# A change to a kernel

A Trainium2 kernel in raw Bass. Each change is traced through the code before it is run; then its result is given, and at the end why.

## The inputs

From the reference program:

~~~python
kernel_name = 'mk_rec_standalone_d1_rec_r8_a6d737'
_drawn_inputs = setup_inputs
def setup_inputs(seed: int=0):
    np.random.seed(seed)
    _w = jnp.asarray
    def _rec_inputs():
        import jax
        import jax.numpy as jnp
        _rk = jax.random.key(seed)
        r_x = -0.000112629 + 1.00026 * jax.random.normal(jax.random.fold_in(_rk, 1), (1024, 50, 300), jnp.float32)
        r_label_embedding = -1.64977e-06 + 0.999867 * jax.random.normal(jax.random.fold_in(_rk, 2), (1024, 200, 300), jnp.float32)
        return (r_x, r_label_embedding)
    r_x, r_label_embedding = _rec_inputs()
    def _L0_rec_setup():
        import jax, jax.numpy as jnp
        import numpy as np
        E, U, C, T, N, B, K = (300, 300, 4, 8, 50, 512, 200)
        P = E * (E - 1) // 2
        PAD = jnp.float32(-2 ** 32 + 1)
        def _attn_pool(x, mask, w_a, b_a, w_b):
            score = jnp.exp((x @ w_a + b_a) @ w_b)
            score = jnp.where(mask == 0, PAD, score)
            p = jax.nn.softmax(score, axis=1)
            return jnp.einsum('bne,bn->be', x, p[..., 0])
        key = jax.random.key(seed)
        ks = jax.random.split(key, 20)
        s = 0.02
        return {'x': jax.random.normal(ks[0], (B, N, E), jnp.float32), 'label_embedding': jax.random.normal(ks[1], (B, K, U), jnp.float32), 'w1': jax.random.normal(ks[2], (E, T), jnp.float32) * s, 'b1': jnp.zeros((T,), jnp.float32), 'w2': jax.random.normal(ks[3], (T, 1), jnp.float32) * s, 'w3': jax.random.normal(ks[4], (E, T), jnp.float32) * s, 'b3': jnp.zeros((T,), jnp.float32), 'w4': jax.random.normal(ks[5], (T, 1), jnp.float32) * s, 'w5': jax.random.normal(ks[6], (2 * E, E), jnp.float32) * s, 'b5': jnp.zeros((E,), jnp.float32), 'w6': jax.random.normal(ks[7], (E, E), jnp.float32) * s, 'b6': jnp.zeros((E,), jnp.float32), 'w7': jax.random.normal(ks[8], (P, E), jnp.float32) * s, 'b7': jnp.zeros((E,), jnp.float32), 'w8': jax.random.normal(ks[9], (2 * E, U), jnp.float32) * s, 'b8': jnp.zeros((U,), jnp.float32), 'v': jax.random.uniform(ks[10], (E, C), jnp.float32)}
    _L0_rec_all = _L0_rec_setup()
    _L0_rec_in = {k: v for k, v in _L0_rec_all.items() if k in ('w1', 'b1', 'w2', 'w3', 'b3', 'w4', 'w5', 'b5', 'w6', 'b6', 'w7', 'b7', 'w8', 'b8', 'v')}
    del _L0_rec_all
    return {'r_x': r_x, 'r_label_embedding': r_label_embedding, 'L0_rec_w1': _L0_rec_in['w1'], 'L0_rec_b1': _L0_rec_in['b1'], 'L0_rec_w2': _L0_rec_in['w2'], 'L0_rec_w3': _L0_rec_in['w3'], 'L0_rec_b3': _L0_rec_in['b3'], 'L0_rec_w4': _L0_rec_in['w4'], 'L0_rec_w5': _L0_rec_in['w5'], 'L0_rec_b5': _L0_rec_in['b5'], 'L0_rec_w6': _L0_rec_in['w6'], 'L0_rec_b6': _L0_rec_in['b6'], 'L0_rec_w7': _L0_rec_in['w7'], 'L0_rec_b7': _L0_rec_in['b7'], 'L0_rec_w8': _L0_rec_in['w8'], 'L0_rec_b8': _L0_rec_in['b8'], 'L0_rec_v': _L0_rec_in['v']}
def setup_inputs(seed=0):
    import zlib
    import numpy as np
    out = dict(_drawn_inputs(seed))
    spreads = {'L0_rec_b1': (0.0, 0.8),
     'L0_rec_b3': (0.0, 0.8),
     'L0_rec_b5': (0.0, 0.1),
     'L0_rec_b6': (0.0, 0.1),
     'L0_rec_b7': (0.0, 0.1),
     'L0_rec_b8': (0.0, 0.1)}
    factors = {'L0_rec_w1': 8.0, 'L0_rec_w2': 8.0, 'L0_rec_w3': 8.0, 'L0_rec_w4': 8.0}
    for name, (base, spread) in spreads.items():
        noise = np.random.default_rng([zlib.crc32(name.encode()), seed]).standard_normal(out[name].shape)
        drawn = base * np.exp(spread * noise) if base else spread * noise
        out[name] = jnp.asarray(drawn.astype(out[name].dtype))
    for name, factor in factors.items():
        out[name] = (out[name] * factor).astype(out[name].dtype)
    return out
~~~

## The kernel

This version passes the check below. Parts that the changes do not touch are left out, as marked.

~~~python
from contextlib import ExitStack
import concourse.bass as bass
import numpy as np
from concourse import mybir
F32 = mybir.dt.float32
U32 = mybir.dt.uint32
BF16 = mybir.dt.bfloat16
ALU = mybir.AluOpType
ACT = mybir.ActivationFunctionType
AX = mybir.AxisListType
P = 128
E = 300
PAD = float(-2 ** 32 + 1)
# ... lines 14 to 24 stand in the diff
        buf, first = len(kinds), 1 if k == 0 else 0
        if kind == "A":
            units.append(("A", buf, first, QUAD - first))
            units.append(("B", buf, 0, QUAD))
            if k == 0:
                units.append(("A32", buf, 0, 1))
            units.append(("A64", buf, first, QUAD - first))
            for left in ("B32", "B64", "B96", "C"):
                units.append((left, buf, 0, QUAD))
        elif kind == "B":
            units.append(("B", buf, first, QUAD - first))
            if k == 0:
                units.append(("B32", buf, 0, 1))
            units.append(("B64", buf, first, QUAD - first))
            units.append(("C", buf, 0, QUAD))
        elif kind == "D":
            units.append(("A", buf, 0, QUAD))
# ... lines 42 to 50 stand in the diff
    p = np.arange(P)
    base = {"A": p, "B": P + p, "C": 2 * P + p % 32}
    for name in LEFTS[:-1]:
        base[name] = "AB".index(name[0]) * P + (p + int(name[1:])) % P
    half = np.concatenate([np.arange(64), P + np.arange(64)])
    own = [(half, half + 64)]
    for i in range(7):
        q = p % REST
        own.append((2 * P + q, 2 * P + (q + 3 * i + 1 + p // REST) % REST))
    left, right = np.full(P, -1), np.full(P, -1)
# ... lines 61 to 66 left out
    tiles = []
    for left, buf, j0, n in UNITS:
        kind, k = KINDS[buf]
        for j in range(j0, j0 + n):
            if left == "own":
                tiles.append(own[sum(CUSTOM[:k]) + j])
            elif kind == "D":
                tiles.append((base[left], 2 * P + 32 + (p + QUAD * k + j) % 12))
            else:
                tiles.append((base[left], "AB".index(kind) * P + (p + QUAD * k + j) % P))
    return np.array([t[0] for t in tiles]), np.array([t[1] for t in tiles])
LAST_ROWS = 50
# ... lines 79 to 87 stand in the diff
    B, N, _ = x.shape
    K = label.shape[1]
    HID = w24.shape[0]
    VC = vleft.shape[1] // NT
    CHUNKS = [(c * P, min(P, E - c * P)) for c in range((E + P - 1) // P)]
    NCH = len(CHUNKS)
    NBT = B // P
    NS = 2 * NBT
    UB = P // FOLD
    M = 2 * UB
    PARTS = P // 2 // UB
    T = N // FOLD
    TT = PARTS * T
    XROWS = 2 * TT
    XSLOTS = 9
# ... lines 103 to 106 left out
    SSLOTS = 3
    CSLOTS = 4
# ... lines 109 to 113 left out
    SHIFT = FIRST_USE[KINDS.index(("A", 5))]
    BEGIN = [NU * (b // 2) + SHIFT * (b % 2) for b in range(NBT)]
    END = [p + NU for p in BEGIN]
    POS = END[-1]
    def live(p):
        return [b for b in range(NBT) if BEGIN[b] <= p < END[b]]
    def live_at(n):
# ... lines 121 to 152 stand in the diff
        a, z = DOTS[s]
        return XROWS * min(max(q + 1 - a, 0), z - a) // (z - a)
    LATER = 11
    EARLY_ROWS = 80
    LABELS_BY = {START - 1: 0}
    for q in range(START, POS):
        done = 0
        for b in range(NBT - 1):
            steps = range(END[b] + LATER, END[b + 1] + LATER if b < NBT - 2 else POS)
            share = [1 if any(a <= k < z for a, z in DOTS) else 2 for k in steps]
            rows = K if b < NBT - 2 else EARLY_ROWS
            done += rows * sum(w for k, w in zip(steps, share) if k <= q) // sum(share)
# ... lines 165 to 167 left out
    for q in range(POS, STOP):
        LABELS_BY[q] = LABELS_BY[q - 1] + LR
    FIRST_SHARED = NBT * LC - TAIL_CHUNKS
# ... lines 171 to 177 stand in the diff
    L_COUNT = [L_SLOT[:n + 1].count(L_SLOT[n]) for n in range(NBT * LC)]
    L_LOAD = []
    for n in range(NBT * LC):
        free = L_END[L_BEFORE[n]] if L_BEFORE[n] is not None else X_WIDE_DONE if n < NARROW else X_DONE
        L_LOAD.append(max(free, L_LOAD[-1] if n else free))
    def x_free(s):
        return 0 if s == 1 else DOTS[s][1] + X_FREE
# ... lines 185 to 189 left out
    with ctx:
        def sb(name, shape, dt=F32):
            return ctx.enter_context(nc.sbuf_tensor(name, shape, dt))
        def sem(name):
            return ctx.enter_context(nc.semaphore(name))
        def sems(name, n):
            return [sem(f"{name}{k}") for k in range(n)]
        stream = sb("stream", [P, max(XSLOTS * T, LSLOTS * LR) * E])
        xring = stream[:, 0:XSLOTS * T * E].rearrange("p (k t e) -> p k t e", k=XSLOTS, t=T)
        lring = stream[:, 0:LSLOTS * LR * E].rearrange("p (k r e) -> p k r e", k=LSLOTS, r=LR)
        wring = sb("wring", [P, WSLOTS, WCOLS])
        sring = sb("sring", [P, SSLOTS, 2, QUAD, P])
        cring = sb("cring", [P, CSLOTS, 2, QUAD, P])
        NAMES = ("A", "B") + LEFTS
        lefts = sb("lefts", [P, (len(NAMES) * 4 + 2) * P])
        hC = sb("hC", [P, 4, P])
# ... lines 206 to 218 stand in the diff
        headmask = sb("headmask", [P, 2])
# ... lines 220 to 228 stand in the diff
        junk = sb("junk", [P, 2, 2, E], BF16)
        absjunk = sb("absjunk", [P, 2, E], BF16)
        absum = sb("absum", [P, 3, TT])
        masked = sb("masked", [P, 3, TT])
        padv = sb("padv", [P, 1])
        tick = sb("tick", [P, 1])
        cspace = cring[:].rearrange("p s h j l -> p (s h j l)")
        w1T = cspace[0:HID, 0:2 * E + 2].rearrange("p (k e) -> p k e", k=2)
        w2sb = sb("w2sb", [HID, 2])
# ... lines 238 to 245 stand in the diff
                 for b in range(NBT)]
        A0, B0, C0 = 0, A_ROWS, A_ROWS + B_ROWS
        D0 = C0 + C_ROWS
        bank = [ctx.enter_context(nc.psum_tensor(f"bank{k}", [P, 512], F32)) for k in range(8)]
        acc, pooled, side = bank[0:4], bank[4:6], bank[6:8]
        setup_in = sem("setup_in")
        v_in = sem("v_in")
        w_in = sem("w_in")
        consts = sem("consts")
        vconsts = sem("vconsts")
        set_mm = sem("set_mm")
        u_ready = sem("u_ready")
        g_ready = sem("g_ready")
        x_in = sems("x_in", XSLOTS)
        l_in = sems("l_in", LSLOTS)
        s_in = sems("s_in", SSLOTS)
# ... lines 262 to 264 left out
        dots_done = sem("dots_done")
        abs_done = sem("abs_done")
        exp_done = sem("exp_done")
        link = sem("link")
        max_done = sem("max_done")
        prob_raw = sem("prob_raw")
        den_done = sem("den_done")
        wts_done = sem("wts_done")
        x_used = sem("x_used")
        pool_out = sem("pool_out")
# ... lines 275 to 280 stand in the diff
        c_ready = sem("c_ready")
        c_used = sem("c_used")
        w7_ready = sem("w7_ready")
        f7_out = sem("f7_out")
        out8_ready = sem("out8_ready")
        l_used = sem("l_used")
        l_product = sem("l_product")
        l_summed = sem("l_summed")
# ... lines 289 to 292 left out
        maxi = [small[:, k, :, 3 * TT:3 * TT + PARTS] for k in range(3)]
        maxo = [small[:, k, :, 3 * TT + PARTS:3 * TT + 2 * PARTS] for k in range(3)]
        part = [small[:, k, :, 3 * TT + 2 * PARTS:3 * TT + 3 * PARTS] for k in range(3)]
        by_part = lambda a: a.rearrange("p h (j t) -> p h j t", t=T)
        x_v = x.rearrange("(s b) (f t) e -> s (b f) t e", b=UB, f=FOLD)
        label_v = label.rearrange("(m p) (c r) e -> m p c r e", p=P, r=LR)
        out_v = out.rearrange("(m p) k -> m p k", p=P)
        def left_at(name, b):
# ... lines 301 to 306 stand in the diff
            def rows_in(dst, src, s):
# ... lines 308 to 317 stand in the diff
                else:
                    sp.wait_ge(x_used, WIDE if n < NARROW else NS)
                sp.dma_start(lring[:, L_SLOT[n]], label_v[n // LC, :, n % LC]).then_inc(l_in[L_SLOT[n]], 16)
            def turned(b, row, pitch, rows, tiles):
                return bass.AP(hrows[b].tensor, row * P, [[P, rows], [pitch * P, tiles], [1, P]])
            def left_load(b):
                if b >= 4:
                    sp.wait_ge(c_ready, END[b - 4])
                sp.wait_ge(a_stored[b], 16 * 2)
                for name in ("A32", "A64"):
                    row = A0 + int(name[1:])
                    sp.dma_start(left_of(name, b), hrows[b][row:row + P]).then_inc(lefta_in[b], 16)
                sp.wait_ge(bc_stored[b], 16 * 4)
                for name in ("B32", "B64", "B96"):
                    row = B0 + int(name[1:])
                    sp.dma_start(left_of(name, b), hrows[b][row:row + P]).then_inc(leftb_in[b], 16)
                four = bass.AP(hrows[b].tensor, C0 * P, [[0, 4], [P, 32], [1, P]])
                sp.dma_start(left_of("C", b), four).then_inc(leftb_in[b], 16)
            def s_load(n):
                kind, own = KINDS[n % BUFS]
                s = s_in[n % SSLOTS]
                for b in live_at(n):
                    tiles = sring[:, n % SSLOTS, b % 2]
                    sp.wait_ge(a_stored[b], 16 * 2)
                    if kind != "A":
                        sp.wait_ge(bc_stored[b], 16 * 4)
                    if kind == "D":
                        sp.wait_ge(d_stored[b], 16 * 2)
                    if kind in ("A", "B", "D"):
                        row = {"A": A0, "B": B0, "D": D0}[kind] + QUAD * own
# ... lines 348 to 381 stand in the diff
                if q == 0:
                    s_load(0)
# ... lines 384 to 390 stand in the diff
                if 0 <= q < POS:
                    for n in BUFFERS:
# ... lines 393 to 399 stand in the diff
                    l_load(n)
        @block.gpsimd
        def _(pool):
            ki = [0]
            def step(ins):
                ki[0] += 1
                ins.then_inc(consts, 1)
# ... lines 407 to 410 left out
            def again(b, row, src, s):
                n = src.shape[0]
                times, rest = (P + n - 1) // n, (P + n - 1) % n
                dst = bass.AP(hrows[b].tensor, row * P, [[P, n], [n * P, times], [1, P]])
                pool.dma_start(dst, src.unsqueeze(1).to_broadcast([n, times, P])).then_inc(s, 16)
                row += n * times
                pool.dma_start(hrows[b][row:row + rest], src[0:rest]).then_inc(s, 16)
            def rows_out(b):
                pool.wait_ge(h_ready, b + 1)
                hB = left_of("B", b)
                pool.dma_start(hrows[b][B0:B0 + P], hB).then_inc(bc_stored[b], 16)
                pool.dma_start(hrows[b][B0 + P:B0 + B_ROWS], hB[0:B_ROWS - P]).then_inc(bc_stored[b], 16)
                again(b, C0, hC[0:REST, b % 4, :], bc_stored[b])
                again(b, D0, hC[32:REST, b % 4, :], d_stored[b])
            def scores_out(m):
                ends = [max(n for n in range((m + 1) * LC) if SHARED[n] == kind) for kind in set(SHARED[:(m + 1) * LC])]
                for n in ends:
# ... lines 428 to 434 stand in the diff
            for b in range(2):
                pool.wait_ge(out_stored[b], 16 * (NBT // 2))
        @block.tensor
        def _(pe):
            ops = [0]
            def side_bank():
                ops[0] += 1
                if ops[0] > 2:
                    pe.wait_ge(side_ev, ops[0] - 2)
                return side[(ops[0] - 1) % 2]
            def turn(src):
                dst = side_bank()
                for c, (o, n) in enumerate(CHUNKS):
                    mm = pe.transpose(dst[0:n, c * P:(c + 1) * P], src[:, o:o + n], ident[:])
                mm.then_inc(side_mm, 1)
            def pool_rows(s):
# ... lines 451 to 453 left out
                dst = pooled[s % 2]
                for t in range(T):
                    for j in range(PARTS):
                        pe.matmul(dst[j * M:(j + 1) * M, 0:E], wts[:, j * T + t].rearrange("p h b -> p (h b)"),
                                  xring[:, X_SLOT[s * PARTS + j], t, :], start=(t == 0), stop=(t == T - 1))
                for j in range(PARTS):
                    mm = pe.matmul(dst[j * M:(j + 1) * M, E:E + 2], both[:].rearrange("p h b -> p (h b)"),
                                   part[s % 3][:, :, j], start=True, stop=True)
# ... lines 462 to 488 stand in the diff
                for b in live(p):
                    if p == BEGIN[b] and b >= 4:
# ... lines 491 to 496 left out
                for j in range(n):
                    t = UNIT_TILE[p % NU] + j
                    rows = P if p % NU != SHORT else LAST_ROWS
                    w = wring[0:rows, n_block % WSLOTS, (t - first) * E:(t - first + 1) * E]
                    for b in live(p):
                        mm = pe.matmul(acc[b % 4][:, 0:E], cring[0:rows, p % CSLOTS, b % 2, j0 + j, :], w,
                                       start=(p == BEGIN[b] and j == 0), stop=(p == END[b] - 1 and j == n - 1))
                mm.then_inc(c_used, 1)
# ... lines 505 to 516 stand in the diff
                pe.matmul(side[hd][:, 0:E + 1], w2bc[:, hd, :], w1T[:, hd, :],
                          start=True, stop=True).then_inc(set_mm, 1)
            pe.wait_ge(consts, 2)
            pe.wait_ge(u_ready, 2)
            pe.wait_ge(vconsts, 6)
            for q in range(START, STOP):
                if 0 <= q < POS:
                    unit(q)
                for s in at(POOL, q):
# ... lines 526 to 536 stand in the diff
                for b in ended(OUT8, q):
                    out8_all(b)
        @block.scalar
        def _(act):
            ops = [0]
            def side_bank():
                ops[0] += 1
                act.wait_ge(side_mm, ops[0])
                return side[(ops[0] - 1) % 2]
            def cp(dst, src):
                return nc.scalar.activation(dst, src, ACT.Copy)
            def biased(dst, src, col):
                return nc.scalar.activation(dst, src, ACT.Identity, bias=col)
            def absolute(s, r):
                n, k = s * PARTS + r // T, s * TT + r
                if r % T == 0:
                    act.wait_ge(x_in[X_SLOT[n]], 16 * X_COUNT[n])
# ... lines 554 to 557 left out
            def exps(s):
                act.wait_ge(dots_done, TT * (s + 1))
                for hd in range(2):
                    ins = nc.scalar.activation(expo[s % 3][:, hd, :], dots[s % 3][:, hd, :], ACT.Exp,
                                               bias=ubc[:, hd, E:E + 1])
                ins.then_inc(exp_done, 1)
# ... lines 564 to 571 left out
            def pools_turned(s):
                src, b = side_bank(), s % 2 * (P // 2)
                for c, (_, n) in enumerate(CHUNKS):
                    ins = cp(poolT[0:n, c, :, b:b + P // 2].rearrange("p h (j u) -> p h j u", u=UB),
# ... lines 576 to 603 stand in the diff
                    act.wait_ge(*released((b - 3) * LC - 1))
                cp(out8[:, b % 4, :], src[:, 0:E]).then_inc(side_ev, 1)
                act.wait_ge(side_ev, ops[0])
                act.sem_inc(out8_ready, 1)
            def w7_load(n):
                k = BLOCKS[n][1]
                a, z = UNIT_TILE[k * WUNITS] * E, UNIT_TILE[min((k + 1) * WUNITS, NU)] * E
# ... lines 611 to 613 left out
            def w7_scale(p):
# ... lines 615 to 618 left out
                for t in range(UNIT_TILE[u], UNIT_TILE[u + 1] - folded(p)):
                    w = wring[:, n % WSLOTS, (t - first) * E:(t - first + 1) * E]
                    ins = nc.scalar.activation(w, w, ACT.Copy, scale=gcol[:, t:t + 1])
                ins.then_inc(w7_ready, 1)
            def sums(n):
                m, q0 = n // LC, n % LC * LR
                act.wait_ge(l_product, released(n)[1])
                for k in range(LR):
                    row = lring[:, L_SLOT[n], k, :]
                    ins = nc.scalar.activation(row, row, ACT.Copy, accum_out=score[:, m % 2, q0 + k:q0 + k + 1])
                ins.then_inc(l_summed, 1)
# ... lines 630 to 632 left out
            for q in range(START, STOP):
                for s in range(NS):
                    for r in range((x_rows(s, q - 1) + 1) // 2, (x_rows(s, q) + 1) // 2):
                        absolute(s, r)
                for s in at(EXP, q):
# ... lines 638 to 643 stand in the diff
                    if q + AHEAD < POS:
                        w7_scale(q + AHEAD)
                for s in at(POOL_OUT, q):
# ... lines 647 to 653 left out
                    for p in range(AHEAD):
                        w7_scale(p)
# ... lines 656 to 674 stand in the diff
            for hd in range(2):
                dve.wait_ge(set_mm, hd + 1)
                nc.vector.tensor_copy(ubc[:, hd, :], side[hd][:, 0:E + 1]).then_inc(u_ready, 1)
# ... lines 678 to 680 left out
            nc.vector.tensor_reduce(gcol[:], vp.rearrange("p (t c) -> p t c", c=VC), AX.X, ALU.add).then_inc(g_ready, 1)
            dve.wait_ge(u_ready, 2)
            dve.wait_ge(consts, 2)
            nc.vector.tensor_reduce(onehot[:], ident[:].rearrange("p (u f) -> p u f", f=FOLD), AX.X,
                                    ALU.add).then_inc(vconsts, 1)
            nc.vector.tensor_reduce(headmask[:], ident[:].rearrange("p (j h u) -> p h j u", h=2, u=UB), AX.XY,
# ... lines 687 to 693 stand in the diff
                n, k = s * PARTS + c, s * TT + r // 2
                if t == 0 and hd == 0:
                    dve.wait_ge(x_in[X_SLOT[n]], 16 * X_COUNT[n])
                if r % 2 == 0 and k >= 2:
                    dve.wait_ge(dots_done, k - 1)
                ins = nc.vector.scalar_tensor_tensor(
                    out=junk[:, k % 2, r % 2, :], in0=xring[:, X_SLOT[n], t, :], scalar=1.0,
                    in1=ubc[:, hd, 0:E], op0=ALU.mult, op1=ALU.mult, accum_out=dots[s % 3][:, hd, c * T + t:c * T + t + 1])
                if r % 2 == 1:
                    ins.then_inc(dots_done, 1)
            LINKS = 3 + 2 * len(ROUNDS)
            def linked(ins, n, j):
                ins.then_inc(link, 1)
# ... lines 707 to 709 left out
            def maxima(n):
# ... lines 711 to 715 left out
                for hd in range(2):
                    ins = nc.vector.copy_predicated(expo[k][:, hd, :], masked[:, k, :].bitcast(U32),
# ... lines 718 to 727 left out
            def weights(n):
                k = n % 3
                dve.wait_ge(prob_raw, n + 1)
                if n >= 1:
                    dve.wait_ge(x_used, n)
# ... lines 733 to 736 left out
            def denominators(n):
                dve.wait_ge(x_used, n + 1)
                nc.vector.scalar_tensor_tensor(
                    out=denjunk[:], in0=pooled[n % 2][:, E:E + 2], scalar=1.0, in1=headmask[:], op0=ALU.mult,
                    op1=ALU.mult, accum_out=den[:, n % 2, 0:1]).then_inc(den_done, 1)
                dve.wait_ge(den_done, 2 * n + 1)
# ... lines 743 to 749 stand in the diff
                left, buf, j0, n = UNITS[p % NU]
                nb = p // NU * BUFS + buf
                tiles = live(p)
                rows = P if p % NU != SHORT else LAST_ROWS
                for b in tiles:
                    if p == BEGIN[b]:
                        dve.wait_ge(h_ready, b + 1)
                    if p == BEGIN[b] + 2:
                        dve.wait_ge(lefta_in[b], 16 * 2)
# ... lines 759 to 766 stand in the diff
                    b, whole = tiles[0], n - folded(p)
                    cut = lambda ring, k, j, m: ring[0:rows, k, b % 2, j:j + m, :]
                    one = left_of(left, b)[0:rows] if left != "own" else None
                    for j in range(j0 + whole, j0 + n):
# ... lines 771 to 792 stand in the diff
                if k == 0:
                    dve.wait_ge(out8_ready, m + 1)
# ... lines 795 to 798 left out
                if SHARED[n]:
                    if r == 0:
                        rows = lring[:, L_SLOT[n]]
# ... lines 802 to 805 left out
                ins = nc.vector.scalar_tensor_tensor(
                    out=row_in, in0=row_in, scalar=1.0, in1=out8[:, m % 4, :], op0=ALU.mult, op1=ALU.mult,
                    accum_out=score[:, m % 2, k:k + 1])
                if r == LR - 1:
                    ins.then_inc(l_used, 1)
# ... lines 811 to 824 left out
def kernel(**inputs):
# ... lines 826 to 828 left out
    par = lambda name: given["L0_rec_" + name]
    left, right = tile_rows()
# ... lines 831 to 843 left out
    rows = -(-x.shape[1] // FOLD) * FOLD
    padded_x = np.zeros((x.shape[0], rows, x.shape[2]), x.dtype)
    padded_x[:, :x.shape[1]] = x
    arrays = {
        "x": padded_x,
        "label": given["r_label_embedding"],
# ... lines 850 to 856 stand in the diff
        "w7p": by_row(par("w7"), pair),
        "vleft": by_row(par("v"), left),
        "vright": by_row(par("v"), right),
    }
    arrays = {f"in_{name}": np.ascontiguousarray(a) for name, a in arrays.items()}
    nc = bacc.Bacc("TRN2", target_bir_lowering=False, num_devices=1)
    args = [nc.dram_tensor(name, a.shape, mybir.dt.from_np(a.dtype), kind="ExternalInput").ap()
            for name, a in arrays.items()]
    users, labels = given["r_label_embedding"].shape[:2]
    args.append(nc.dram_tensor("scores", (users, labels), F32, kind="ExternalOutput").ap())
# ... lines 867 to 869 left out
~~~

## The check

Each version is built for the chip and then run in the instruction-level simulator with its race detector on. The run must end, and the outputs must be finite and agree with the reference within bounds. A version can fail by a data race, a semaphore race, a deadlock, NaN or inf, wrong values, a read of memory that it has not written, or a refusal by the build. The simulator fills memory that was never written with NaN and refuses most reads of bytes that still belong to an earlier tile.

## Change 1, to the kernel above

~~~diff
--- before.py
+++ after.py
@@ -14,11 +14,12 @@
 REST = E - 2 * P
 FOLD = 8
 QUAD = 4
-CUSTOM = (4, 4, 1)
-NA, NB, ND = 8, 8, 3
+CUSTOM = (2, 2, 2, 2, 1)
+NB = 8
 LEFTS = ("A32", "A64", "B32", "B64", "B96", "C")
 ORDER = (("A", 0), ("A", 1), ("D", 0), ("A", 2), ("own", 0), ("A", 3), ("D", 1), ("A", 4), ("own", 1), ("A", 5),
-         ("D", 2), ("A", 6), ("own", 2), ("A", 7)) + tuple(("B", k) for k in range(NB))
+         ("D", 2), ("A", 6), ("own", 2), ("A", 7), ("own", 3), ("B", 0), ("B", 1), ("own", 4)) + tuple(
+             ("B", k) for k in range(2, NB))
 def unit_table():
     units, kinds = [], []
     for kind, k in ORDER:
@@ -42,9 +43,6 @@
             units.append(("B", buf, 0, QUAD))
         else:
             units.append(("own", buf, 0, CUSTOM[k]))
-            kinds.append(("own right", k))
-            kinds.append(("own left", k))
-            continue
         kinds.append((kind, k))
     return units, kinds
 def tile_rows():
@@ -79,9 +77,9 @@
 UNITS, KINDS = unit_table()
 BUFS = len(KINDS)
 NU = len(UNITS)
-SHORT = next(k for k, u in enumerate(UNITS) if KINDS[u[1]] == ("own right", 2))
-FIRST_USE = [min(k for k, u in enumerate(UNITS) if u[1] == b or u[0] == "own" and u[1] == b - 1) for b in range(BUFS)]
-LAST_USE = [max(k for k, u in enumerate(UNITS) if u[1] == b or u[0] == "own" and u[1] == b - 1) for b in range(BUFS)]
+SHORT = next(k for k, u in enumerate(UNITS) if KINDS[u[1]] == ("own", 4))
+FIRST_USE = [min(k for k, u in enumerate(UNITS) if u[1] == b) for b in range(BUFS)]
+LAST_USE = [max(k for k, u in enumerate(UNITS) if u[1] == b) for b in range(BUFS)]
 NT = sum(u[3] for u in UNITS)
 UNIT_TILE = [sum(u[3] for u in UNITS[:k]) for k in range(NU + 1)]
 def rec_kernel(nc, x, label, w13, w24, w5, w6t, w8, bcols, b8, w7p, vleft, vright, out):
@@ -121,32 +119,33 @@
         return live(NU * (n // BUFS) + FIRST_USE[n % BUFS])
     def folded(p):
         n = UNITS[p % NU][3]
-        return 0 if len(live(p)) == 2 or n == 1 else min(2, n - 1) if p < NU else 1
+        return 0 if len(live(p)) == 2 or n == 1 else min(2, n - 1)
     BLOCKS = [(c, k) for c in range(-(-POS // NU)) for k in range(NWB) if c * NU + k * WUNITS < POS]
     FROM = [c * NU + k * WUNITS for c, k in BLOCKS]
     LAST = [min(c * NU + min((k + 1) * WUNITS, NU), POS) - 1 for c, k in BLOCKS]
     BLOCK_OF = [n for n in range(len(BLOCKS)) for _ in range(FROM[n], LAST[n] + 1)]
     BUFFERS = [n for n in range(BUFS * len(set(c for c, _ in BLOCKS))) if
                NU * (n // BUFS) + LAST_USE[n % BUFS] < POS]
-    DOTS = [(-34, -27), (-27, -20), (-20, -6), (-6, 14), (14, 32), (32, 50), (50, 60), (60, 70), (70, 80), (80, 92),
-            (103, 117), (126, 140), (149, 163), (172, 186), (195, 209), (218, 232)]
+    DOTS = [(-34, -27), (-27, -20), (-20, -4), (0, 18), (18, 34), (34, 50), (50, 60), (60, 70), (70, 80), (80, 92),
+            (105, 119), (128, 142), (151, 165), (174, 188), (197, 211), (220, 234)]
     START = DOTS[0][0]
     ROWS = [(t // T, t % T, hd) for t in range(TT) for hd in range(2)]
     WIDE = 10
     X_SLOT = [n % XSLOTS if n < WIDE * PARTS else XSLOTS - PARTS + n % PARTS for n in range(NS * PARTS)]
     X_BEFORE = [max([k for k in range(n) if X_SLOT[k] == X_SLOT[n]], default=None) for n in range(NS * PARTS)]
     X_COUNT = [X_SLOT[:n + 1].count(X_SLOT[n]) for n in range(NS * PARTS)]
-    EXP, MAX, SOFT, WEIGH, POOL, DEN, POOL_OUT, TURN, MIX = range(9)
-    LATE = (0, 1, 1, 2, 3, 8, 8, 9, 12)
-    HEAD = {0: (0, 2, 3, 3, 3, 6, 7, 7, 0), 1: (0, 1, 1, 2, 2, 6, 6, 6, 7)}
-    X_FREE = 7
-    STORED = 5
+    EXP, MAX, SOFT, WEIGH, POOL, DEN, POOL_OUT, TURN, TURN_OUT, MIX, MIX_OUT, HTURN, H_OUT = range(13)
+    LATE = (0, 1, 1, 2, 3, 8, 8, 9, 10, 12, 13, 14, 15)
+    HEAD = {0: (0, 2, 3, 3, 3, 6, 7, 7, 8, 0, 0, 0, 0), 1: (0, 1, 1, 2, 2, 6, 6, 6, 7, 7, 7, 7, 7)}
+    X_FREE = 5
+    L_FREE = 8
+    STORED = 7
     F7_OUT, F7_TURN, OUT8 = 1, 2, 4
     W68 = -23
     def at(event, q):
         return [s for s in range(NS) if DOTS[s][1] - 1 + HEAD.get(s, LATE)[event] == q]
-    def mixed(q):
-        return [s // 2 for s in at(MIX, q) if s % 2 == 1]
+    def whole(event, q):
+        return [s // 2 for s in at(event, q) if s % 2 == 1]
     def ended(back, q):
         return [b for b in range(NBT) if END[b] - 1 + back == q]
     def x_rows(s, q):
@@ -171,7 +170,7 @@
     SHARED = [n >= FIRST_SHARED and n % 5 != 4 and n < NBT * LC - 1 for n in range(NBT * LC)]
     L_END = [min(q for q in LABELS_BY if LABELS_BY[q] >= (n + 1) * LR) for n in range(NBT * LC)]
     NARROW = LSLOTS - 6
-    X_WIDE_DONE, X_DONE = DOTS[WIDE - 1][1] + X_FREE, DOTS[NS - 1][1] + X_FREE
+    X_WIDE_DONE, X_DONE = DOTS[WIDE - 1][1] + L_FREE, DOTS[NS - 1][1] + L_FREE
     L_WIDE = next(n for n in range(2 * NARROW, NBT * LC, NARROW) if L_END[n - 1 - NARROW] >= X_DONE - 1)
     L_SLOT = [n % NARROW if n < L_WIDE else (n - L_WIDE + NARROW) % LSLOTS for n in range(NBT * LC)]
     L_BEFORE = [max([k for k in range(n) if L_SLOT[k] == L_SLOT[n]], default=None) for n in range(NBT * LC)]
@@ -206,13 +205,15 @@
         poolT = sb("poolT", [P, NCH, 2, P])
         flat = sb("flat", [P, 2, E])
         flat7 = sb("flat7", [P, E])
-        f7T = sb("f7T", [P, NCH, P])
+        f7T = sb("f7T", [P, 2, P])
+        hflat = sb("hflat", [P, E])
         wts = sb("wts", [P, TT, 2, UB])
         out8 = sb("out8", [P, 4, E])
         score = sb("score", [P, 2, K])
         w5sb = sb("w5sb", [P, 2 * NCH, E])
-        w68 = sb("w68", [P, NCH, E])
-        w8b = sb("w8b", [P, NCH, E])
+        w68 = sb("w68", [P, 2, E])
+        w8b = sb("w8b", [P, 2, E])
+        wlast = sb("wlast", [P, E])
         ubc = sb("ubc", [P, 2, E + 1])
         onehot = sb("onehot", [P, UB])
         both = sb("both", [P, 2, UB])
@@ -220,9 +221,8 @@
         den = sb("den", [P, 2, 2])
         denjunk = sb("denjunk", [P, 2])
         ident = sb("ident", [P, P])
-        ones = sb("ones", [1, P])
         b8row = sb("b8row", [1, E])
-        brow = sb("brow", [1, E])
+        lastone = sb("lastone", [1, REST + 1])
         bcol = sb("bcol", [P, 3, NCH])
         gcol = sb("gcol", [P, NT])
         small = sb("small", [P, 3, 2, 3 * TT + 3 * PARTS])
@@ -238,8 +238,8 @@
         w2bc = sb("w2bc", [HID, 2, P])
         scratch = wring[:].rearrange("p s c -> p (s c)")
         vl, vr, vp = (scratch[:, k * NT * VC:(k + 1) * NT * VC] for k in range(3))
-        w6T, w8a = (scratch[:, 3 * NT * VC + k * NCH * E:3 * NT * VC + (k + 1) * NCH * E].rearrange(
-            "p (c e) -> p c e", e=E) for k in range(2))
+        w8a, w6T = (scratch[:, 3 * NT * VC + k * NCH * E:3 * NT * VC + k * NCH * E + NCH * (E + k)].rearrange(
+            "p (c e) -> p c e", c=NCH) for k in range(2))
         A_ROWS, B_ROWS = P + 64, P + 96
         C_ROWS, D_ROWS = P + REST - 1, P + 11
         hrows = [nc.dram_tensor(f"hrows{b}", [A_ROWS + B_ROWS + C_ROWS + D_ROWS, P], F32, kind="Internal").ap()
@@ -275,6 +275,8 @@
         side_mm = sem("side_mm")
         side_ev = sem("side_ev")
         h_ready = sem("h_ready")
+        h_rows = sem("h_rows")
+        a_ready = sem("a_ready")
         a_stored = sems("a_stored", NBT)
         bc_stored = sems("bc_stored", NBT)
         d_stored = sems("d_stored", NBT)
@@ -301,6 +303,10 @@
             return (NAMES.index(name) * 4 + b % 2 * 2 + b // 2 % 2) * P
         def left_of(name, b):
             return lefts[:, left_at(name, b):left_at(name, b) + P]
+        def x_load(queue, n):
+            if X_BEFORE[n] is not None:
+                queue.wait_ge(x_used, X_BEFORE[n] // PARTS + 1)
+            queue.dma_start(xring[:, X_SLOT[n]], x_v[n]).then_inc(x_in[X_SLOT[n]], 16)
         block = ctx.enter_context(nc.Block())
         @block.sync
         def _(sp):
@@ -308,10 +314,6 @@
                 full = E // P
                 sp.dma_start(dst[:, 0:full, :], src[0:full * P, :].rearrange("(c p) n -> p c n", p=P)).then_inc(s, 16)
                 sp.dma_start(dst[0:E - full * P, full, :], src[full * P:E, :]).then_inc(s, 16)
-            def x_load(n):
-                if X_BEFORE[n] is not None:
-                    sp.wait_ge(x_used, X_BEFORE[n] // PARTS + 1)
-                sp.dma_start(xring[:, X_SLOT[n]], x_v[n]).then_inc(x_in[X_SLOT[n]], 16)
             def l_load(n):
                 if L_BEFORE[n] is not None:
                     sp.wait_ge(*released(L_BEFORE[n]))
@@ -348,34 +350,36 @@
                         src = bass.AP(hrows[b].tensor, row * P, [[P, P], [1, QUAD * P]])
                         sp.dma_start(tiles.rearrange("p j l -> p (j l)"), src).then_inc(s, 16)
                         continue
-                    left = kind == "own left"
-                    if own < 2:
-                        j0 = 1 - own
+                    for side in range(2):
+                        j0, n = 2 * side, CUSTOM[own]
+                        if own == 4:
+                            for r in range(4):
+                                row = C0 + 40 + r + (0 if side else 3)
+                                src = bass.AP(hrows[b].tensor, row * P, [[0 if side else 3 * P, 7], [1, P]])
+                                sp.dma_start(tiles[7 * r:7 * r + 7, j0, :], src).then_inc(s, 16)
+                            row = C0 + (0 if side else 22)
+                            sp.dma_start(tiles[28:LAST_ROWS, j0, :], hrows[b][row:row + 22]).then_inc(s, 16)
+                            continue
                         if own == 0:
-                            half = 0 if left else 64
-                            sp.dma_start(tiles[0:64, 0, :], hrows[b][A0 + half:A0 + half + 64]).then_inc(s, 16)
-                            sp.dma_start(tiles[64:P, 0, :], hrows[b][B0 + half:B0 + half + 64]).then_inc(s, 16)
-                        i0, ni = (0, 3) if own == 0 else (3, 4)
+                            half = 0 if side else 64
+                            sp.dma_start(tiles[0:64, j0, :], hrows[b][A0 + half:A0 + half + 64]).then_inc(s, 16)
+                            sp.dma_start(tiles[64:P, j0, :], hrows[b][B0 + half:B0 + half + 64]).then_inc(s, 16)
+                            j0, n = j0 + 1, 1
+                        i0 = max(0, 2 * own - 1)
                         for k, (r0, r1) in enumerate(((0, REST), (REST, 2 * REST), (2 * REST, P))):
-                            src = turned(b, C0, 0, r1 - r0, ni) if left else turned(b, C0 + 3 * i0 + 1 + k, 3, r1 - r0, ni)
-                            sp.dma_start(tiles[r0:r1, j0:j0 + ni, :], src).then_inc(s, 16)
-                    else:
-                        for r in range(4):
-                            pitch = 0 if left else 3 * P
-                            row = C0 + 40 + r + (0 if left else 3)
-                            src = bass.AP(hrows[b].tensor, row * P, [[pitch, 7], [1, P]])
-                            sp.dma_start(tiles[7 * r:7 * r + 7, 0, :], src).then_inc(s, 16)
-                        row = C0 + (0 if left else 22)
-                        sp.dma_start(tiles[28:LAST_ROWS, 0, :], hrows[b][row:row + 22]).then_inc(s, 16)
+                            src = turned(b, C0, 0, r1 - r0, n) if side else turned(b, C0 + 3 * i0 + 1 + k, 3, r1 - r0, n)
+                            sp.dma_start(tiles[r0:r1, j0:j0 + n, :], src).then_inc(s, 16)
             sp.dma_start(w1T, w13.rearrange("h (k e) -> h k e", k=2)).then_inc(setup_in, 16)
             sp.dma_start(w2sb[:], w24).then_inc(setup_in, 16)
             for n in range(XSLOTS):
-                x_load(n)
+                x_load(sp, n)
             rows_in(w5sb[:, 0:NCH], w5[0:E, :], w_in)
             rows_in(w5sb[:, NCH:2 * NCH], w5[E:2 * E, :], w_in)
             rows_in(w6T, w6t, w_in)
             rows_in(w8a, w8[0:E, :], w_in)
-            rows_in(w8b, w8[E:2 * E, :], w_in)
+            sp.dma_start(w8b[:], w8[E:E + 2 * P, :].rearrange("(c p) n -> p c n", p=P)).then_inc(w_in, 16)
+            sp.wait_ge(vconsts, 7)
+            sp.dma_start(wlast[64:64 + REST, :], w8[E + 2 * P:2 * E, :]).then_inc(w_in, 16)
             sp.dma_start(b8row[:], b8.rearrange("(o e) -> o e", o=1)).then_inc(w_in, 16)
             sp.dma_start(bcol[:].rearrange("p k c -> p (k c)"), bcols).then_inc(w_in, 16)
             for q in range(START, STOP):
@@ -384,7 +388,8 @@
                     left_load(0)
                     s_load(1)
                 for n in [n for n in range(XSLOTS, NS * PARTS) if x_free(X_BEFORE[n] // PARTS) == q]:
-                    x_load(n)
+                    if X_BEFORE[n] < 2 * PARTS:
+                        x_load(sp, n)
                 if q == 0:
                     for n in range(2, SSLOTS):
                         s_load(n)
@@ -393,7 +398,7 @@
                         if NU * (n // BUFS) + LAST_USE[n % BUFS] == q and n + SSLOTS in BUFFERS:
                             sp.wait_ge(c_ready, q + 1)
                             s_load(n + SSLOTS)
-                    for b in mixed(q - STORED):
+                    for b in whole(H_OUT, q - STORED):
                         if b >= 1:
                             left_load(b)
                 for n in [n for n in range(NBT * LC) if L_LOAD[n] == q]:
@@ -428,7 +433,7 @@
                     pool.wait_ge(*released(n))
                 pool.dma_start(out_v[m], score[:, m % 2, :]).then_inc(out_stored[m % 2], 16)
             for q in range(START, STOP + 1):
-                for b in mixed(q):
+                for b in whole(H_OUT, q):
                     rows_out(b)
                 for m in [m for m in range(NBT) if L_END[(m + 1) * LC - 1] + 1 == q]:
                     scores_out(m)
@@ -462,27 +467,24 @@
                 mm.then_inc(x_used, 1)
             def mix(b):
                 pe.wait_ge(side_ev, ops[0])
+                dst = side_bank()
+                for q in range(2 * NCH):
+                    nk = CHUNKS[q % NCH][1]
+                    mm = pe.matmul(dst[:, 0:E], poolT[0:nk, q % NCH, q // NCH, :], w5sb[0:nk, q, :],
+                                   start=(q == 0), stop=(q == 2 * NCH - 1))
+                mm.then_inc(side_mm, 1)
+            def fold_w8():
+                pe.wait_ge(w_in, 16 * 12)
+                pe.wait_ge(vconsts, 7)
                 for o, n in CHUNKS:
                     dst = side_bank()
-                    for q in range(2 * NCH):
-                        nk = CHUNKS[q % NCH][1]
-                        mm = pe.matmul(dst[0:n, 0:P], w5sb[0:nk, q, o:o + n], poolT[0:nk, q % NCH, q // NCH, :],
-                                       start=(q == 0), stop=(q == 2 * NCH - 1))
-                    mm.then_inc(side_mm, 1)
-            def fold_w8():
-                pe.wait_ge(w_in, 16 * 12)
-                for o, n in CHUNKS:
-                    dst = side_bank()
+                    if o + n == E:
+                        n += 1
+                        pe.matmul(dst[0:n, 0:E], lastone[:], b8row[:], start=True, stop=False)
                     for c, (_, nk) in enumerate(CHUNKS):
                         mm = pe.matmul(dst[0:n, 0:E], w6T[0:nk, c, o:o + n], w8a[0:nk, c, :],
-                                       start=(c == 0), stop=(c == NCH - 1))
+                                       start=(c == 0 and n <= P and o + n <= E), stop=(c == NCH - 1))
                     mm.then_inc(side_mm, 1)
-                dst = side_bank()
-                pe.matmul(dst[0:1, 0:E], ones[:, 0:1], b8row[:], start=True, stop=False)
-                for c, (_, nk) in enumerate(CHUNKS):
-                    mm = pe.matmul(dst[0:1, 0:E], bcol[0:nk, 1, c:c + 1], w8a[0:nk, c, :],
-                                   start=False, stop=(c == NCH - 1))
-                mm.then_inc(side_mm, 1)
             def unit(p):
                 _, _, j0, n = UNITS[p % NU]
                 n_block = BLOCK_OF[p]
@@ -505,12 +507,12 @@
             def out8_all(b):
                 pe.wait_ge(side_ev, ops[0])
                 dst = side_bank()
-                pe.matmul(dst[:, 0:E], ones[:], brow[:], start=True, stop=False)
-                for c, h in enumerate((left_of("A", b), left_of("B", b), hC[0:REST, b % 4, :])):
-                    pe.matmul(dst[:, 0:E], h, w68[0:CHUNKS[c][1], c, :], start=False, stop=False)
-                for c, (_, n) in enumerate(CHUNKS):
-                    mm = pe.matmul(dst[:, 0:E], f7T[0:n, c, :], w8b[0:n, c, :], start=False, stop=(c == NCH - 1))
-                mm.then_inc(side_mm, 1)
+                pe.matmul(dst[:, 0:E], left_of("A", b), w68[:, 0, :], start=True, stop=False)
+                pe.matmul(dst[:, 0:E], left_of("B", b), w68[:, 1, :], start=False, stop=False)
+                for c in range(2):
+                    pe.matmul(dst[:, 0:E], f7T[:, c, :], w8b[:, c, :], start=False, stop=False)
+                pe.matmul(dst[:, 0:E], hC[0:64 + REST, b % 4, :], wlast[0:64 + REST, :],
+                          start=False, stop=True).then_inc(side_mm, 1)
             pe.wait_ge(setup_in, 32)
             pe.wait_ge(vconsts, 3)
             for hd in range(2):
@@ -526,11 +528,14 @@
                     pool_rows(s)
                 if q == W68:
                     fold_w8()
-                for b in mixed(q):
-                    mix(b)
                 for s in at(TURN, q):
                     pe.wait_ge(pool_out, s + 1)
                     turn(flat[:, s % 2, :])
+                for b in whole(MIX, q):
+                    mix(b)
+                for b in whole(HTURN, q):
+                    pe.wait_ge(side_ev, ops[0])
+                    turn(hflat[:])
                 for b in ended(F7_TURN, q):
                     pe.wait_ge(f7_out, b + 1)
                     turn(flat7[:])
@@ -576,28 +581,28 @@
                              src[0:n, c * P:(c + 1) * P].rearrange("p (j h u) -> p h j u", h=2, u=UB))
                 ins.then_inc(side_ev, 1)
             def features_out(b):
-                for c, (_, n) in enumerate(CHUNKS):
-                    src = side_bank()
-                    dst = hC[0:n, b % 4, :] if c == 2 else left_of("AB"[c], b)
-                    biased(dst, src[0:n, 0:P], bcol[0:n, 0, c:c + 1]).then_inc(side_ev, 1)
-                    if c == 0:
-                        act.wait_ge(side_ev, ops[0])
-                        hA = left_of("A", b)
-                        act.dma_start(hrows[b][A0:A0 + P], hA).then_inc(a_stored[b], 16)
-                        act.dma_start(hrows[b][A0 + P:A0 + A_ROWS], hA[0:A_ROWS - P]).then_inc(a_stored[b], 16)
+                src = side_bank()
+                act.wait_ge(h_rows, 1)
+                hA = left_of("A", b)
+                biased(hA, src[:, 0:P], bcol[:, 0, 0:1]).then_inc(a_ready, 1)
+                act.wait_ge(a_ready, b + 1)
+                act.dma_start(hrows[b][A0:A0 + P], hA).then_inc(a_stored[b], 16)
+                act.dma_start(hrows[b][A0 + P:A0 + A_ROWS], hA[0:A_ROWS - P]).then_inc(a_stored[b], 16)
+                biased(left_of("B", b), src[:, P:2 * P], bcol[:, 0, 1:2])
+                biased(hC[0:REST, b % 4, :], src[0:REST, 2 * P:3 * P], bcol[0:REST, 0, 2:3]).then_inc(side_ev, 1)
                 act.wait_ge(side_ev, ops[0])
                 act.sem_inc(h_ready, 1)
             def folded_out():
+                act.wait_ge(vconsts, 7)
                 for c, (_, n) in enumerate(CHUNKS):
                     src = side_bank()
-                    cp(w68[0:n, c, :], src[0:n, 0:E]).then_inc(side_ev, 1)
+                    dst = wlast[0:n + 1, :] if c == 2 else w68[:, c, :]
+                    cp(dst, src[0:n + 1 if c == 2 else n, 0:E]).then_inc(side_ev, 1)
+            def f7_turned(b):
                 src = side_bank()
-                cp(brow[:], src[0:1, 0:E]).then_inc(side_ev, 1)
-            def f7_turned():
-                src = side_bank()
-                for c, (_, n) in enumerate(CHUNKS):
-                    ins = biased(f7T[0:n, c, :], src[0:n, c * P:(c + 1) * P], bcol[0:n, 2, c:c + 1])
-                ins.then_inc(side_ev, 1)
+                for c in range(2):
+                    biased(f7T[:, c, :], src[:, c * P:(c + 1) * P], bcol[:, 2, c:c + 1])
+                biased(hC[64:64 + REST, b % 4, :], src[0:REST, 2 * P:3 * P], bcol[0:REST, 2, 2:3]).then_inc(side_ev, 1)
             def out8_done(b):
                 src = side_bank()
                 if b >= 4:
@@ -638,6 +643,9 @@
                     exps(s)
                 for s in at(SOFT, q):
                     softexp(s)
+                for n in [n for n in range(XSLOTS, NS * PARTS) if x_free(X_BEFORE[n] // PARTS) == q]:
+                    if X_BEFORE[n] >= 2 * PARTS:
+                        x_load(act, n)
                 if 0 <= q < POS:
                     if q in FROM and FROM.index(q) + 2 < len(BLOCKS):
                         w7_load(FROM.index(q) + 2)
@@ -656,19 +664,21 @@
                 for b in ended(F7_OUT, q):
                     act.wait_ge(c_used, END[b])
                     cp(flat7[:], acc[b % 4][:, 0:E]).then_inc(f7_out, 1)
-                for s in at(TURN, q - 1):
+                for s in at(TURN_OUT, q):
                     pools_turned(s)
+                for b in whole(MIX_OUT, q):
+                    cp(hflat[:], side_bank()[:, 0:E]).then_inc(side_ev, 1)
+                for b in whole(H_OUT, q):
+                    features_out(b)
                 for b in ended(F7_TURN, q - 1):
-                    f7_turned()
+                    f7_turned(b)
                 for b in ended(OUT8, q - 1):
                     out8_done(b)
-                for b in mixed(q):
-                    features_out(b)
                 for n in [n for n in range(FIRST_SHARED, NBT * LC) if SHARED[n] and L_END[n] == q]:
                     sums(n)
         @block.vector
         def _(dve):
-            nc.vector.memset(ones[:], 1.0).then_inc(vconsts, 1)
+            nc.vector.memset(lastone[:], 1.0).then_inc(vconsts, 1)
             nc.vector.memset(padv[:], PAD).then_inc(vconsts, 1)
             dve.wait_ge(setup_in, 32)
             nc.vector.tensor_copy(w2bc[:], w2sb[:].unsqueeze(2).to_broadcast([HID, 2, P])).then_inc(vconsts, 1)
@@ -687,7 +697,10 @@
                                     ALU.add).then_inc(vconsts, 1)
             dve.wait_ge(vconsts, 5)
             nc.vector.tensor_copy(both[:], onehot[:].unsqueeze(1).to_broadcast([P, 2, UB])).then_inc(vconsts, 1)
-            dve.wait_ge(vconsts, 6)
+            nc.vector.memset(lastone[:, 0:REST], 0.0)
+            nc.vector.memset(wlast[32:64, :], 0.0).then_inc(vconsts, 1)
+            nc.vector.memset(hC[32:64], 1.0).then_inc(h_rows, 1)
+            dve.wait_ge(vconsts, 7)
             dve.wait_ge(g_ready, 2)
             def score_row(s, r):
                 c, t, hd = ROWS[r]
@@ -743,7 +756,7 @@
                 nc.vector.reciprocal(den[:, n % 2, 1:2], den[:, n % 2, 0:1]).then_inc(den_done, 1)
             def loads_of(n):
                 kind, k = KINDS[n % BUFS]
-                return len(live_at(n)) * ((5, 3, 5)[k] if kind.startswith("own") else 1)
+                return len(live_at(n)) * ((10, 6, 6, 6, 10)[k] if kind == "own" else 1)
             def landed(n):
                 return sum(loads_of(k) for k in range(n % SSLOTS, n + 1, SSLOTS))
             def products(p):
@@ -759,8 +772,6 @@
                     if p == BEGIN[b] + 4 - b % 2:
                         dve.wait_ge(leftb_in[b], 16 * 4)
                 dve.wait_ge(s_in[nb % SSLOTS], 16 * landed(nb))
-                if left == "own":
-                    dve.wait_ge(s_in[(nb + 1) % SSLOTS], 16 * landed(nb + 1))
                 if p >= CSLOTS:
                     dve.wait_ge(c_used, p - CSLOTS + 1)
                 if len(tiles) == 1:
@@ -771,22 +782,22 @@
                         t = UNIT_TILE[p % NU] + j - j0
                         nc.vector.scalar_tensor_tensor(
                             out=cut(cring, p % CSLOTS, j, 1)[:, 0],
-                            in0=one if one is not None else cut(sring, (nb + 1) % SSLOTS, j, 1)[:, 0],
+                            in0=one if one is not None else cut(sring, nb % SSLOTS, j + 2, 1)[:, 0],
                             scalar=gcol[0:rows, t:t + 1], in1=cut(sring, nb % SSLOTS, j, 1)[:, 0],
                             op0=ALU.mult, op1=ALU.mult)
                     in0 = (one.unsqueeze(1).to_broadcast([rows, whole, P]) if one is not None
-                           else cut(sring, (nb + 1) % SSLOTS, j0, whole))
+                           else cut(sring, nb % SSLOTS, 2, whole))
                     nc.vector.tensor_tensor(cut(cring, p % CSLOTS, j0, whole), in0, cut(sring, nb % SSLOTS, j0, whole),
                                             ALU.mult).then_inc(c_ready, 1)
                     return
-                cut = lambda ring, k: ring[0:rows, k, :, j0:j0 + n, :]
+                cut = lambda ring, k, j: ring[0:rows, k, :, j:j + n, :]
                 if left == "own":
-                    in0 = cut(sring, (nb + 1) % SSLOTS)
+                    in0 = cut(sring, nb % SSLOTS, 2)
                 else:
                     even, odd = (left_at(left, b) for b in sorted(tiles, key=lambda b: b % 2))
                     two = lefts[:, even:even + 2 * (odd - even)].rearrange("p (h l) -> p h l", h=2)[:, :, 0:P]
                     in0 = two.unsqueeze(2).to_broadcast([P, 2, n, P])
-                nc.vector.tensor_tensor(cut(cring, p % CSLOTS), in0, cut(sring, nb % SSLOTS),
+                nc.vector.tensor_tensor(cut(cring, p % CSLOTS, j0), in0, cut(sring, nb % SSLOTS, j0),
                                         ALU.mult).then_inc(c_ready, 1)
             def label_row(m, k):
                 n, r = m * LC + k // LR, k % LR
@@ -850,7 +861,7 @@
         "w13": np.concatenate([par("w1").T, par("b1")[:, None], par("w3").T, par("b3")[:, None]], 1),
         "w24": np.concatenate([par("w2"), par("w4")], 1),
         "w5": par("w5"),
-        "w6t": par("w6").T,
+        "w6t": np.concatenate([par("w6").T, par("b6")[:, None]], 1),
         "w8": par("w8"),
         "bcols": np.concatenate([cols(par("b5")), cols(par("b6")), cols(par("b7"))], 1),
         "b8": par("b8"),
~~~

### Trace

1. Hunks in the diff's order.
 - `CUSTOM` becomes (2,2,2,2,1). `ORDER` holds five "own" entries, each with one buffer instead of two; `SHORT`, `FIRST_USE` and `LAST_USE` follow.
 - `folded`, `DOTS`, the event tables, `X_FREE`, `L_FREE` and `STORED` are retimed, and `mixed` becomes `whole`.
 - `f7T`, `w68`, `w8b` shrink; `hflat`, `wlast`, `lastone` are new; `w6T` gets 301 columns.
 - New semaphores `h_rows`, `a_ready`; `x_load` is shared by SP and ACT.
 - `s_load` is rewritten for own buffers; the `w_in` DMAs change.
 - PE `mix`, `fold_w8`, `out8_all` and ACT `features_out`, `folded_out`, `f7_turned` change, with new side-bank steps.
 - DVE gets new memsets; `products` reads left tiles from the same slot at `j + 2`; `w6t` gains b6.

2. Counts. A0 gives 8 units, seven other A buffers 7 each, D 2 each, own 1 each, B0 4, other B 3 each: NU = 57+6+5+25 = 93. BUFS = 24. SHIFT is the first unit of A5: 8+7+2+7+1+7+2+7+1 = 42. With NBT = 8, BEGIN = 0, 42, 93, 135, 186, 228, 279, 321 and POS = 414.

3. Does `w_in` still reach 16*12? w5 gives 4 DMAs, w6T 2, w8a 2, w8b 1, wlast 1, b8row 1, bcol 1: 12. SP first waits `vconsts` 7, which DVE reaches using `setup_in`, issued earlier by SP, and the setup constants. The printed SP stream issues no v load. Nothing printed makes a cycle.

4. Bias folding. Chunk 2 has o = 256 and n = 45. The K=1 matmul from `lastone` starts the bank with only column 44 nonzero, so b8 lands in row 44. The c==0 matmul then has `o + n <= E` false (301), so start is False and it adds. Row 44 receives b6·w8a + b8. Chunks 0 and 1 start normally. `scratch` is needed up to 3*351*4 + 900 + 903 = 6015 columns against 6012 before; WCOLS stands in left-out lines, and growth is three columns.

5. Is every row of the last `out8` matmul (K = 108) written? `hC` rows 0..43 come from features, 44..63 from the memset to 1.0, 64..107 from `f7_turned`. `wlast` rows 0..44 come from `folded_out`, 45..63 are zero, 64..107 are DMA'd. ACT waits `h_rows` 1 before features and `vconsts` 7 before `wlast`; PE gets both through `side_ev`. Starts 32 and 64 are quadrant starts. Closed.

6. Do the side banks stay in step? PE order within a step is TURN, MIX, HTURN, F7_TURN, OUT8; ACT's is TURN_OUT, MIX_OUT, H_OUT, f7, out8. For s = 1, TURN is at -15 and MIX, HTURN, H_OUT all at -14. PE's MIX waits for `side_ev` 5 (fold 3 plus two turns), and HTURN waits for 6 from MIX_OUT. For s = 9, MIX 103, MIX_OUT 104, HTURN 105, H_OUT 106, after out8 of batch 0 at 97. Last, s = 15 has H_OUT 248, before BEGIN 321. In order.

7. x loads. Tiles 9..12 load at -22 and 13..16 at 0, on SP. Tile 17 loads on ACT at q = 1, waiting `x_used` 3 from POOL at -2. Tiles 44..47 load at 124 for DOTS starting 128. Each slot's next load follows `x_used`, so the two issuing queues do not overlap on a slot.

8. Own load counts. Own 0: two sides times (2+3) = 10. Own 1 to 3: 2*3 = 6. Own 4: 2*(4+1) = 10. `loads_of` gives (10,6,6,6,10) per live batch. Agreed.

9. Where do the own tiles go? In `s_load(n)`, `s = s_in[n % SSLOTS]` is taken once, but `for b in live_at(n):` recomputes `tiles = sring[:, n % SSLOTS, b % 2]` on every trip. The new body assigns `j0, n = 2 * side, CUSTOM[own]`, and for own 0 `j0, n = j0 + 1, 1`. The parameter `n` is thus replaced before a second live batch. Does a second trip exist, and does the slot differ?
 - own 0 is buffer 4, slot 1; n is left as 1, slot 1. Harmless.
 - own 1 is buffer 8, slot 2; n is left as 2, slot 2. Harmless.
 - own 2 is buffer 12, slot 0; n is left as 2, slot 2. Different.
 - own 3 is buffer 14, slot 2; n = 2. Harmless.
 - own 4 is buffer 17, slot 2; n = 1, slot 1. Different.
 BUFS = 24 is a multiple of 3, so later passes repeat this.

10. Own 2 in the first pass. Its unit is p = 42+7+2+7 = 58, with batches 0 and 1 both live. Trip b = 0 writes slot 0, half 0. Trip b = 1 writes slot 2, half 1, and increments `s_in[0]`. `s_load(12)` is issued at q = 48, the last use of buffer 9, after `c_ready` 49.

11. Who uses slot 2, half 1 then? Buffer 11 (A6) belongs to slot 2. It was issued at q = 41, after own 1's last use, and its b = 1 load goes to exactly that half, incrementing `s_in[2]`. DVE reads it in units 51..57. SP waits on neither `s_in[2]` nor `c_ready` 58 before the stray DMAs. `c_ready` 49 only shows that units through 48 are done. So the own-2 writes are unordered with A6's DMA write and with DVE's reads. The Trainium skill's DMA page says that two DMAs are not ordered without a completion wait, even on one queue.

12. Effect on values. DVE's unit 58 reads `sring` slot 0 for both halves. Half 1 still holds A5's tiles for batch 1, so batch 1 gets stale factors. The count on `s_in[0]` is nevertheless met, so nothing hangs. Own 4 repeats the fault into slot 1.

13. Forecast. The setup, side-bank, bias and x-load changes close. The overwritten `n` is certain at build time and makes unordered DMA writes into a slot still being filled or read. Wrong values would also follow, but the race detector should meet the overlap around step 48 before any output is compared. A data race is expected first.

Verdict before the run: it fails with a data race (chance of passing: 4 in 100).

### Result

The version failed with a data race.

~~~text
RaceCondition: Single-core race (core 0)
WRITE(sring) without proper synchronization with prior op WRITE(sring) that updates s_in2 to 160, but this WRITE only waited on s_in2 >= 128. Both are SDMA packets (numbered per (queue, engine) ring, over the whole run, in the order their producers registered them): prior is packets on HWDGE queue of SP (qSPDynamicHW) engines 0,1,2,3,4,5,6,7,8,9,10,11,12,13,14,15 (#71 on engine 0); current is packets on HWDGE queue of SP (qSPDynamicHW) engines 0,1,2,3,4,5,6,7,8,9,10 (#78 on engine 0): the two DMAs spray these bytes over their engines differently (or the simulator does not know which engine mov [cut]
Prior Instruction I-170 :  SP DMACopy wait:S[a_stored1]>=32 out=[dt.float32@sring_set+2560:[[3072, 128], [1, 512]]] in=[dt.float32@hrows1_set+3072:[[128, 128], [1, 512]]] queue=qSPDynamicHW mode=Copy oob_is_err=True cce_op=AluOpType.bypass single_packet=False ant_dge_precooked=True  update:S[s_in2]+=16
Current Instruction I-182 :  SP DMACopy wait:S[bc_stored1]>=64 out=[dt.float32@sring_set+2560:[[3072, 44], [128, 2], [1, 128]]] in=[dt.float32@hrows1_set+54528:[[128, 44], [384, 2], [1, 128]]] queue=qSPDynamicHW mode=Copy oob_is_err=True cce_op=AluOpType.bypass single_packet=False ant_dge_precooked=True  update:S[s_in0]+=16
~~~

## Trying a fix

Steps 9 to 11 found this. Offset 2560 is `sring` slot 2, half 1; source 54528 is row C0+10, own 2. I-170 is A6's load bringing `s_in2` to 160. Own 4 has the same slip. The tile count needs its own name, leaving `n` as buffer index.

~~~diff
--- before.py
+++ after.py
@@ -352,5 +352,5 @@
                         continue
                     for side in range(2):
-                        j0, n = 2 * side, CUSTOM[own]
+                        j0, ni = 2 * side, CUSTOM[own]
                         if own == 4:
                             for r in range(4):
@@ -365,9 +365,9 @@
                             sp.dma_start(tiles[0:64, j0, :], hrows[b][A0 + half:A0 + half + 64]).then_inc(s, 16)
                             sp.dma_start(tiles[64:P, j0, :], hrows[b][B0 + half:B0 + half + 64]).then_inc(s, 16)
-                            j0, n = j0 + 1, 1
+                            j0, ni = j0 + 1, 1
                         i0 = max(0, 2 * own - 1)
                         for k, (r0, r1) in enumerate(((0, REST), (REST, 2 * REST), (2 * REST, P))):
-                            src = turned(b, C0, 0, r1 - r0, n) if side else turned(b, C0 + 3 * i0 + 1 + k, 3, r1 - r0, n)
-                            sp.dma_start(tiles[r0:r1, j0:j0 + n, :], src).then_inc(s, 16)
+                            src = turned(b, C0, 0, r1 - r0, ni) if side else turned(b, C0 + 3 * i0 + 1 + k, 3, r1 - r0, ni)
+                            sp.dma_start(tiles[r0:r1, j0:j0 + ni, :], src).then_inc(s, 16)
             sp.dma_start(w1T, w13.rearrange("h (k e) -> h k e", k=2)).then_inc(setup_in, 16)
             sp.dma_start(w2sb[:], w24).then_inc(setup_in, 16)
~~~

With `ni` for the tile count, both live batches address the slot of buffer `n`, the one that `s_in[n % SSLOTS]` and the `c_ready` wait protect. DMA counts, tile counts and space stay the same, so `loads_of` still agrees. The race stopped the run near step 48, so later retimed parts, such as x loads from ACT, label loads and `hC` reuse, have not been exercised. They look closed from the printed lines, and a hidden second fault is the main risk. Chance of passing: 82 in 100.

The patched version passed the check.

The pass confirms that own loads built from the kept `n` meet the checks in the simulator, and that no second fault showed behind the race; the patched version was not run on a chip. The patch cures the fault: it corrects the slot address and adds no wait. It gives up no overlap and no part of the change. Own 4 is mended by the same first line; no run tested that line alone. The text before the run counted the x loads from ACT among the parts not exercised, which holds only for the later ones: tile 17 loads on ACT at q = 1 and DVE reads it for the dots of steps 18 to 33, before the race near step 48.

## Why change 1 failed

The rule is that of the code: a name from which each trip of a loop recomputes an address must still hold the intended value on every trip. Before the change, `i0, ni = (0, 3) if own == 0 else (3, 4)` kept the count under another name, so both trips used the slot whose last use the `c_ready` wait covers. The code puts the write in the wrong slot; the Trainium skill's page on DMA supplies the ordering rule: two DMAs that write the same bytes are ordered only by a completion wait, even on one queue. A chip would be harmed: batch 1's half of slot 0 keeps A5's tiles, whatever the DMA order (not run).

The trace in hindsight. The forecast was right. Step 9 decided it, by seeing that `n` is replaced before the second live batch and by testing each own buffer's slot, and step 11 named the half that the message confirms. Step 4 left the `wring` space to a left-out WCOLS; the patched version shares that layout and was built, so the space fits. Its pass also supports, in the simulator, the closures on bias folding, side banks, `x_load` and the setup waits. The wrong values forecast in step 12 were not run.

To carry over. When a rewritten loop body introduces a local count, check that its name does not replace one that later trips still read, such as a parameter that chooses a ring slot, and try every case with two live batches, since some values leave the slot unchanged.
